# A change to a kernel

A Trainium2 kernel in Tile. Each change is traced through the code before it is run; then its result is given, and at the end why.

## The inputs

From the reference program:

~~~python
kernel_name = 'mk_xattn_ffn_d1_seqx_r8_18c863'
~~~

The reference program's inputs, by name, type and shape:

~~~text
x: float32 [8, 128, 512]
ctx_4096: float32 [8, 128, 512]
mask_1x1xSxS2_bk0: bool [1, 1, 128, 128]
L0_xattn_Wq: float32 [512, 4096]
L0_xattn_Wk: float32 [512, 1024]
L0_xattn_Wv: float32 [512, 1024]
L0_xattn_Wo: float32 [4096, 512]
L0_ffn_w1: float32 [1376, 512]
L0_ffn_w2: float32 [1376, 512]
L0_ffn_w3: float32 [512, 1376]
~~~

## The kernel

This version passes the check below.

~~~python
import math
from contextlib import ExitStack
import numpy as np
import concourse.bass as bass
import concourse.tile as tile
from concourse import mybir
from concourse.masks import make_identity
from concourse._compat import with_exitstack
F32 = mybir.dt.float32
F32R = mybir.dt.float32r
BF16 = mybir.dt.bfloat16
I32 = mybir.dt.int32
U8 = mybir.dt.uint8
AF = mybir.ActivationFunctionType
ALU = mybir.AluOpType
AX = mybir.AxisListType
P = 128
B, T, D = 8, 128, 512
NH, NKV, HD = 32, 8, 128
G = NH // NKV
H = 1376
KT = D // P
NHT = (H + P - 1) // P
EPS = 1e-5
ATTN_MULT = 0.08838834764831845
CAP = 30.0
BLK = 64
NF4 = np.array(
    [-1.0, -0.6961928009986877, -0.5250730514526367, -0.39491748809814453,
     -0.28444138169288635, -0.18477343022823334, -0.09105003625154495, 0.0,
     0.07958029955625534, 0.16093020141124725, 0.24611230194568634,
     0.33791524171829224, 0.44070982933044434, 0.5626170039176941,
     0.7229568362236023, 1.0], dtype=np.float32)
BOUNDS = (NF4[:-1] + NF4[1:]) * np.float32(0.5)
BIG = 2.0 ** 100
NEG = [i for i in range(15) if NF4[i] < 0]
POS = [i for i in range(15) if NF4[i + 1] > 0]
def tables():
    e = np.arange(0, HD, 2, dtype=np.float32)
    inv = (np.float32(1.0) / np.float32(10000.0) ** (e / np.float32(HD))).astype(np.float32)
    phase = np.arange(T, dtype=np.float32)[:, None] * inv[None, :]
    phase = np.tile(phase, (1, 2)).T
    cos, sin = np.cos(phase).astype(np.float32), np.sin(phase).astype(np.float32)
    sgn = sin.copy()
    sgn[:HD // 2] *= -1
    bias = np.array([np.nextafter(BOUNDS[i], np.float32(np.inf)) if i in NEG else -BOUNDS[i]
                     for i in range(15)] + [0], dtype=np.float32) * np.float32(BIG)
    return (np.ascontiguousarray(np.stack([cos, sgn])),
            np.ascontiguousarray(np.broadcast_to(bias, (P, 16))))
@with_exitstack
def block_kernel(ctx: ExitStack, tc: tile.TileContext, x, ctxt, mask, wq, wk, wv, wo, w1, w2, w3,
                 rope_tab, nf_bias, out):
    nc = tc.nc
    V, S, Q, E = nc.vector, nc.scalar, nc.gpsimd, nc.tensor
    cp = ctx.enter_context(tc.tile_pool(name="const", bufs=1))
    dram = ctx.enter_context(tc.tile_pool(name="dram", bufs=1, space=bass.MemoryType.DRAM))
    ps = ctx.enter_context(tc.tile_pool(name="ps", bufs=2, space=bass.MemoryType.PSUM))
    tp = ctx.enter_context(tc.tile_pool(name="tp", bufs=2))
    nf = ctx.enter_context(tc.tile_pool(name="nf", bufs=2))
    xp = ctx.enter_context(tc.tile_pool(name="xp", bufs=2))
    ctx.enter_context(tc.manual_schedule())
    def bank(tag, name):
        shape = [P, 1024 if tag == "pv" else 512]
        return ps.tile(shape, F32, tag=tag, name=name, bufs=2 if tag == "q" else 1)[:, :512]
    w12t_d = dram.tile([NHT, 2, P, 2, KT, P], F32, name="w12t_d")
    kr_d = dram.tile([NKV, 2, P, 512], F32, name="kr_d")
    v_d = dram.tile([NKV, P, B, HD], F32, name="v_d")
    dq3_d = dram.tile([P, 4 * H], F32, name="dq3_d")
    ident = cp.tile([P, P], F32, name="ident")
    make_identity(nc, ident)
    warm = bank("pv", "warm")
    for k in range(16):
        E.transpose(warm[:, k % 4 * P:(k % 4 + 1) * P], ident, ident)
    tab = cp.tile([P, 2, T], F32, name="tab")
    bias = cp.tile([P, 16], F32, name="bias")
    acc = [cp.tile([P, D], F32, name=f"acc{b}") for b in range(B)]
    def rsqrt(v, y, n, name):
        i = tp.tile([P, n], I32, tag="rs_i", name=f"i_{name}")
        t = tp.tile([P, n], F32, tag="rs_t", name=f"t_{name}")
        V.tensor_single_scalar(i, v.bitcast(I32), 1, op=ALU.logical_shift_right)
        V.tensor_scalar(y.bitcast(I32), i, -1.0, float(0x5F3759DF), ALU.mult, ALU.add)
        for _ in range(3):
            V.tensor_tensor(t, y, y, ALU.mult)
            V.scalar_tensor_tensor(t, t, -0.5, v, ALU.mult, ALU.mult)
            V.scalar_tensor_tensor(y, t, 1.5, y, ALU.add, ALU.mult)
    class LayerNorm:
        def __init__(self, bs, name):
            self.bs, self.name = list(bs), name
            self.mv = tp.tile([P, len(self.bs), 2], F32, tag="ln_mv", name=f"mv_{name}")
        def sums(self, b):
            st = tp.tile([P, 6], F32, tag="ln_st", name=f"st_{self.name}_{b}")
            V.bn_stats(st, acc[b])
            V.bn_aggr(self.mv[:, self.bs.index(b)], st)
        def finish(self):
            n = len(self.bs)
            self.y = tp.tile([P, n], F32, tag="ln_y", name=f"y_{self.name}")
            v = tp.tile([P, n], F32, tag="ln_v", name=f"v_{self.name}")
            V.tensor_single_scalar(v, self.mv[:, :, 1], EPS, op=ALU.add)
            rsqrt(v, self.y, n, self.name)
        def rows(self, b, tag="xn"):
            i = self.bs.index(b)
            xn = tp.tile([P, D], F32, tag=tag, name=f"xn_{self.name}_{b}")
            V.tensor_scalar(xn, acc[b], self.mv[:, i, 0:1], self.y[:, i:i + 1], ALU.subtract, ALU.mult)
            return xn
    def split(hi, lo, src, engine):
        S.copy(hi, src)
        engine.tensor_tensor(lo, src, hi, ALU.subtract)
    def transposed(hi, lo, src, name, tag):
        pt = bank(tag, f"pt_{name}")
        for k in range(KT):
            E.transpose(pt[:, k * P:(k + 1) * P], src[:, k * P:(k + 1) * P], ident)
        return lambda: split(hi, lo, pt.rearrange("p (k t) -> p k t", k=KT), V)
    def product(out, pairs):
        n = len(pairs)
        for i, ((ah, al), (bh, bl)) in enumerate(pairs):
            E.matmul(out, ah, bl, start=i == 0, stop=False)
            E.matmul(out, ah, bh, start=False, stop=False)
            E.matmul(out, al, bh, start=False, stop=i == n - 1)
    class Unit:
        def __init__(self, i):
            self.i, self.h, self.u = i, i if i < NHT else None, i - NHT
            self.n = 1024 if i < NHT else min(1024, 4 * H - self.u * 1024)
            self.nb = self.n // BLK
        def load(self):
            w = self.w = nf.tile([P, 1024], F32, tag="nf_w", name=f"w_{self.i}")[:, :self.n]
            if self.h is None:
                lo = self.u * 1024
                nc.sync.dma_start(w, w3.rearrange("(p e) h -> p (e h)", e=4)[:, lo:lo + self.n])
                return
            rows = slice(self.h * P, min(H, self.h * P + P))
            n = rows.stop - rows.start
            if n < P:
                Q.memset(w, 0.0)
            for j, src in enumerate((w1, w2)):
                nc.sync.dma_start(w[:n, j * D:(j + 1) * D], src[rows])
        def blocks(self, ap):
            return ap.rearrange("p (b k) -> p b k", k=BLK)
        def each(self, ap):
            return ap.unsqueeze(2).to_broadcast([P, self.nb, BLK])
        def scale(self):
            self.a = nf.tile([P, 16], F32, tag="nf_a", name=f"na_{self.i}")[:, :self.nb]
            r = self.r = nf.tile([P, 16], F32, tag="nf_r", name=f"nr_{self.i}")[:, :self.nb]
            V.tensor_reduce(self.a, self.blocks(self.w), AX.X, ALU.max, apply_absolute_value=True)
            V.tensor_single_scalar(r, self.a, 2.0 ** -126, op=ALU.max)
            V.reciprocal(r, r)
        def normalize(self):
            w = self.blocks(self.w)
            Q.tensor_tensor(w, w, self.each(self.r), ALU.mult)
        def bound(self, i):
            m = nf.tile([P, 1024], BF16, tag="nf_m", name=f"nm_{self.i}_{i}", bufs=3)[:, :self.n]
            up = i in POS
            S.activation(m, self.w, AF.Relu, bias=bias[:, i:i + 1], scale=BIG if up else -BIG)
            step = float(NF4[i + 1] - NF4[i])
            if i == NEG[-1]:
                self.c = ps.tile([P, 1024], F32, tag="c", name=f"nc_{self.i}", bufs=1)[:, :self.n]
                V.tensor_single_scalar(self.c, m, step, op=ALU.min)
            else:
                V.scalar_tensor_tensor(self.c, m, step, self.c, ALU.min,
                                       ALU.subtract if i == POS[0] else ALU.add)
        def finish(self):
            V.tensor_tensor(self.blocks(self.w), self.blocks(self.c), self.each(self.a), ALU.mult)
            if self.h is None:
                lo = self.u * 1024
                nc.sync.dma_start(dq3_d[:, lo:lo + self.n], self.w)
            else:
                fresh.extend(lambda tag, j=j: self.store(j, tag) for j in range(2))
        def store(self, j, tag):
            t = nf.tile([P, 2, KT, P], F32R, tag="nf_t", name=f"dqt_{self.h}_{j}")
            ready = transposed(t[:, 0], t[:, 1], self.w[:, j * D:(j + 1) * D], f"h{self.h}_{j}", tag)
            def later():
                ready()
                nc.sync.dma_start(w12t_d[self.h, j], t.bitcast(F32))
            stored.append(later)
    fresh, to_store, stored = [], [], []
    units = [Unit(i) for i in range(NHT + 6)]
    def quantize():
        for i, u in enumerate(units):
            for k, b in enumerate(NEG[::-1] + POS):
                u.bound(b)
                if i + 1 < len(units):
                    if k == 9 and i > 0:
                        units[i + 1].load()
                    if k == 12:
                        units[i + 1].scale()
                    if k == 13:
                        units[i + 1].normalize()
                if k == 14:
                    u.finish()
                yield
    stream = quantize()
    def pump(n):
        for _ in range(n):
            next(stream, None)
    def store(tag):
        if to_store:
            to_store.pop(0)(tag)
        to_store.extend(fresh)
        fresh.clear()
    def end_store():
        if stored:
            stored.pop()()
    def wide(name, pool=xp):
        return pool.tile([P, 2, KT, 512], F32R, tag="wide", name=name)
    wp = ctx.enter_context(tc.tile_pool(name="wp", bufs=2))
    a1 = ctx.enter_context(tc.tile_pool(name="a1", bufs=1))
    with ExitStack() as c1:
        xT = [wide(f"xT_{i}") for i in range(2)]
        cosq = a1.tile([P, T], F32, name="cosq")
        sgnq = a1.tile([P, T], F32, name="sgnq")
        mt = a1.tile([P, T], F32, name="mt")
        qr = {}
        raw_pool = []
        early = list(acc)
        def stage(src, shape, name):
            if early:
                raw = early.pop(0)
            else:
                raw = raw_pool[-1].tile([P, 512], F32, tag="raw", name=f"raw_{name}", bufs=3 if len(raw_pool) > 1 else 4)
            if len(shape) == 3:
                raw = raw.rearrange("p (k n) -> p k n", k=shape[1])
            nc.sync.dma_start(raw, src)
            return raw
        def columns(w, h, name):
            raw = stage(w[h], [P, KT, HD], name)
            t = wp.tile([P, 2, KT, HD], F32R, tag="wq", name=name, bufs=6)
            return t, lambda: split(t[:, 0], t[:, 1], raw, V if name == "wk_0" else Q)
        def rope(dst, src, cos, sgn, name, engine=None):
            hd = HD // 2
            every = lambda ap: ap.unsqueeze(1).to_broadcast([P, 4, T])
            src4 = src.rearrange("p (b t) -> p b t", t=T)
            c = tp.tile([P, 4, T], F32, tag="t1", name=f"rc_{name}")
            s = tp.tile([P, 4, T], F32, tag="t2", name=f"rs_{name}")
            S.copy(s[:hd], src4[hd:])
            S.copy(s[hd:], src4[:hd])
            V.tensor_tensor(c, src4, every(cos), ALU.mult)
            Q.tensor_tensor(s, s, every(sgn), ALU.mult)
            return lambda: (engine or Q).tensor_tensor(dst, c, s, ALU.add)
        wqt, todo = {}, {}
        def load_q(kv, g):
            wqt[kv, g], todo["q", kv, g] = columns(wq, kv * G + g, f"wq_{kv}_{g}")
        def q_proj(u, g):
            kv, half = divmod(u, 2)
            if g == 0:
                qr[u] = a1.tile([P, 4, G, T], F32, tag="qr", name=f"qr_{u}", bufs=2)
            pq = bank("q", f"pq_{u}_{g}")
            w, t = wqt[kv, g], xT[half]
            product(pq, [((w[:, 0, k], w[:, 1, k]), (t[:, 0, k], t[:, 1, k])) for k in range(KT)])
            return lambda: rope(qr[u][:, :, g, :], pq, cosq, sgnq, f"q{u}_{g}")
        with ExitStack() as c3:
            kv1 = c3.enter_context(tc.tile_pool(name="kv1", bufs=2))
            raw_pool.append(kv1)
            cT = [kv1.tile([P, KT, B * T], F32R, name=f"cT_{i}", bufs=1) for i in range(2)]
            wkt, wvt = {}, {}
            def load_c(half, k):
                cols = slice(half * 512, half * 512 + 512)
                raw = stage(ctxt[k * P:(k + 1) * P, cols], [P, 512], f"c_{half}_{k}")
                return lambda: split(cT[0][:, k, cols], cT[1][:, k, cols], raw, V)
            def load_v(j, k):
                raw = stage(wv[k * P:(k + 1) * P, j * 512:(j + 1) * 512], [P, 512], f"wv_{j}_{k}")
                if (j, k // 2) not in wvt:
                    wvt[j, k // 2] = kv1.tile([P, 2, 2, 512], F32R, tag="wv", name=f"wv_{j}_{k}", bufs=3)
                t = wvt[j, k // 2]
                return lambda: split(t[:, 0, k % 2], t[:, 1, k % 2], raw, (V, Q)[j])
            def load_k(kv, _):
                wkt[kv], later = columns(wk, kv, f"wk_{kv}")
                return later
            def load_first_q(g, _):
                load_q(0, g)
                return todo["q", 0, g]
            def k_proj(kv, half):
                cols = slice(half * 512, half * 512 + 512)
                pk = bank("q", f"pk_{kv}_{half}")
                w = wkt[kv]
                product(pk, [((w[:, 0, k], w[:, 1, k]), (cT[0][:, k, cols], cT[1][:, k, cols])) for k in range(KT)])
                def later():
                    kr = kv1.tile([P, 512], F32, tag="kr", name=f"kr_{kv}_{half}")
                    add = rope(kr.rearrange("p (b t) -> p b t", t=T), pk, tab[:, 0], tab[:, 1], f"k{kv}_{half}",
                               V if kv < 3 else Q)
                    def last():
                        add()
                        nc.sync.dma_start(kr_d[kv, half], kr)
                    return last
                return later
            def v_proj(j, b):
                own = slice(b * T, b * T + T)
                pv = bank(("pv", "wo")[b % 2], f"pvp_{j}_{b}")
                product(pv, [((cT[0][:, k, own], cT[1][:, k, own]),
                              (wvt[j, k // 2][:, 0, k % 2], wvt[j, k // 2][:, 1, k % 2])) for k in range(KT)])
                def later():
                    v = kv1.tile([P, 4, HD], F32, tag="v", name=f"v_{j}_{b}")
                    S.copy(v, pv.rearrange("p (a d) -> p a d", a=4))
                    return lambda: nc.sync.dma_start(
                        v_d[4 * j:4 * j + 4, :, b, :].rearrange("a p d -> p a d"), v)
                return later
            mk8 = a1.tile([P, T], U8, name="mk8")
            def masks():
                mf = tp.tile([P, P], F32, tag="xn", name="mf")
                V.tensor_copy(mf, mk8)
                ones = tp.tile([P, P], F32, tag="xn", name="ones")
                Q.memset(ones, 1.0)
                pm = bank("s", "pm")
                E.transpose(pm[:, :T], mf, ident)
                V.tensor_copy(mt, pm[:, :T])
                pa = bank("s", "pa")
                E.matmul(pa[:, :T], ones, mt, start=True, stop=True)
                some = tp.tile([P, T], F32, tag="t_some", name="some", bufs=1)
                V.tensor_single_scalar(some, pa[:, :T], 1.0, op=ALU.min)
                V.tensor_tensor(cosq, tab[:, 0], some, ALU.mult)
                V.tensor_tensor(sgnq, tab[:, 1], some, ALU.mult)
                V.tensor_scalar(some, some, -1.0, 1.0, ALU.mult, ALU.add)
                V.tensor_tensor(mt, mt, some, ALU.max)
            def normal(b):
                own = slice(b % 4 * T, b % 4 * T + T)
                return transposed(xT[b // 4][:, 0, :, own], xT[b // 4][:, 1, :, own], xn.pop(b), f"x{b}", "s")
            def first():
                units[0].scale()
                units[0].normalize()
            tiles = [("k", 0, 0), ("k", 1, 0), ("k", 2, 0), ("k", 0, 1), ("k", 1, 1), ("k", 2, 1),
                     ("v", 0, 0), ("v", 0, 1), ("k", 3, 0), ("v", 0, 2), ("k", 3, 1), ("v", 0, 3),
                     ("k", 4, 0), ("v", 0, 4), ("k", 4, 1), ("v", 0, 5), ("k", 5, 0), ("v", 0, 6),
                     ("k", 5, 1), ("v", 0, 7), ("k", 6, 0), ("k", 6, 1), ("k", 7, 0), ("v", 1, 0),
                     ("v", 1, 1), ("k", 7, 1)] + [("v", 1, b) for b in range(2, B)] + [("q", 0, g) for g in range(G)]
            make = {"k": k_proj, "v": v_proj, "q": q_proj}
            plan = [[] for _ in range(len(tiles) + 1)]
            def load_tab(*_):
                nc.sync.dma_start(tab, rope_tab.rearrange("c d t -> d c t"))
                return lambda: None
            load = {"t": load_tab, "k": load_k, "c": load_c, "v": load_v, "q": load_first_q}
            loads = [(-1, "k", 0, 0)] + [(-1, "c", 0, k) for k in range(KT)]
            loads += [(-1, "t", 0, 0), (-1, "k", 1, 0), (0, "k", 2, 0), (0, "c", 1, 0), (0, "c", 1, 1), (1, "c", 1, 2), (1, "c", 1, 3)]
            loads += [(2, "v", 0, 0), (2, "v", 0, 1), (3, "v", 0, 2), (3, "v", 0, 3), (5, "k", 3, 0), (9, "k", 4, 0)]
            loads += [(12, "k", 5, 0), (15, "k", 6, 0), (17, "v", 1, 0), (18, "v", 1, 1), (19, "k", 7, 0)]
            loads += [(20, "v", 1, 2), (21, "v", 1, 3)] + [(24 + 2 * g, "q", g, 0) for g in range(G)]
            ready = []
            def advance(n):
                while True:
                    while loads and (early or len(ready) < 4) and loads[0][0] < n + 7:
                        when, what, i, j = loads.pop(0)
                        ready.append((when, load[what](i, j)))
                    if not ready or ready[0][0] > n:
                        return
                    ready.pop(0)[1]()
            plan[2] += [lambda: nc.sync.dma_start(bias, nf_bias), units[0].load]
            plan[3] += [lambda: nc.sync.dma_start(mk8, mask)]
            plan[5] += [units[1].load]
            for b in range(B):
                plan[2 + b].append(lambda b=b: nc.sync.dma_start(acc[b], x[b]))
            ln = LayerNorm(range(B), "x")
            xn, turned = {}, {}
            advance(-1)
            for b in range(B):
                plan[10 + b].append(lambda b=b: ln.sums(b))
                plan[18 + 2 * b].append(lambda b=b: xn.update({b: ln.rows(b)}))
                plan[19 + 2 * b].append(lambda b=b: turned.update({b: normal(b)}))
                plan[20 + 2 * b].append(lambda b=b: turned[b]())
            plan[6].append(first)
            plan[8].append(masks)
            plan[17].append(ln.finish)
            evac, last = None, None
            for n, (what, i, j) in enumerate(tiles):
                done = evac() if evac else None
                evac = make[what](i, j)
                if last:
                    last()
                last = done
                advance(n)
                end_store()
                for f in plan[n]:
                    f()
                if n % 2 == 0 and n >= 20:
                    store("s")
                if n >= 8 and n != 17:
                    pump(1)
            last()
            evac()()
            for f in plan[len(tiles)]:
                f()
        at = c1.enter_context(tc.tile_pool(name="at", bufs=2))
        raw_pool.append(at)
        wot, krt, vt, em, aT, ad = {}, {}, {}, {}, {}, {}
        def load_o(kv, g):
            h = kv * G + g
            raw = stage(wo[h * HD:(h + 1) * HD], [P, D], f"wo_{kv}_{g}")
            t = wot[kv, g] = at.tile([P, 2, D], F32R, tag="wo", name=f"wo_{kv}_{g}", bufs=8)
            todo["o", kv, g] = lambda: split(t[:, 0], t[:, 1], raw, Q if kv else V)
        def load_kv(kv):
            for half in range(2):
                krt[kv, half] = at.tile([P, 512], F32, tag="kr", name=f"krt_{kv}_{half}", bufs=4)
                nc.sync.dma_start(krt[kv, half], kr_d[kv, half])
            vt[kv] = at.tile([P, B, HD + 1], F32, tag="v", name=f"vt_{kv}")
            nc.sync.dma_start(vt[kv][:, :, :HD], v_d[kv])
            Q.memset(vt[kv][:, :, HD:], 1.0)
        def where(i):
            u, bb = divmod(i, 4)
            return u, u // 2, (u % 2) * 4 + bb, bb
        def scores(i):
            u, kv, b, bb = where(i)
            pl = bank("s", f"pl_{i}")
            E.matmul(pl, krt[kv, u % 2][:, bb * T:(bb + 1) * T], qr[u][:, bb].rearrange("p g t -> p (g t)"),
                     start=True, stop=True)
            th = at.tile([P, 512], F32, tag="th", name=f"th_{i}", bufs=3)
            S.activation(th, pl, AF.Tanh, scale=ATTN_MULT / CAP)
            S.activation(th, th, AF.Exp, scale=CAP)
            em[i] = th.rearrange("p (g t) -> p g t", g=G)
            Q.tensor_tensor(em[i], em[i], mt.unsqueeze(1).to_broadcast([P, G, T]), ALU.mult)
        def values(i):
            u, kv, b, bb = where(i)
            ad[i] = at.tile([P, G, HD], F32, tag="ad", name=f"ad_{i}")
            pv = ps.tile([P, G, 256], F32, tag="pv", name=f"pv_{i}", bufs=1)
            for g in range(G):
                E.matmul(pv[:, g, :HD + 1], em[i][:, g], vt[kv][:, b], start=True, stop=True)
            rs = tp.tile([P, G], F32, tag="rs", name=f"rs_{i}")
            V.reciprocal(rs.unsqueeze(2), pv[:, :, HD:HD + 1])
            V.tensor_tensor(ad[i], pv[:, :, :HD], rs.unsqueeze(2).to_broadcast([P, G, HD]), ALU.mult)
        def turn(i):
            aT[i] = at.tile([P, 2, G, T], F32R, tag="aT", name=f"aT_{i}")
            transposed(aT[i][:, 0], aT[i][:, 1], ad[i].rearrange("p g d -> p (g d)"), f"a{i}", "q")()
        def project(i):
            u, kv, b, bb = where(i)
            po = bank("wo", f"po_{i}")
            product(po, [((aT[i][:, 0, g], aT[i][:, 1, g]), (wot[kv, g][:, 0], wot[kv, g][:, 1]))
                         for g in range(G)])
            V.tensor_tensor(acc[b], acc[b], po, ALU.add)
        load_kv(0)
        early.append(tp.tile([P, 512], F32, tag="xn", name="raw_wo_0"))
        for g in range(G):
            load_o(0, g)
        end_store()
        N = 2 * NKV * 4
        xT2 = {}
        def normal2(b, xn, tag):
            if b % 4 == 0:
                xT2[b // 4] = wide(f"xT2_{b // 4}")
            t = xT2[b // 4]
            own = slice(b % 4 * T, b % 4 * T + T)
            return transposed(t[:, 0, :, own], t[:, 1, :, own], xn, f"y{b}", tag)
        w12, hT, ups = {}, {}, []
        def load_w12(h):
            w12[h] = [wp.tile([P, 2, KT, P], F32R, tag="wq", name=f"w12_{h}_{j}", bufs=6) for j in range(2)]
            for j in range(2):
                nc.gpsimd.dma_start(w12[h][j], w12t_d[h, j])
        def gate_up(half, h, pool=None, between=None):
            t = xT2[half]
            pg, pu = bank("q", f"pg_{half}_{h}"), bank(("pv", "wo")[len(ups) % 2], f"pu_{half}_{h}")
            ups.append(h)
            def one(w, p):
                product(p, [((w[:, 0, k], w[:, 1, k]), (t[:, 0, k], t[:, 1, k])) for k in range(KT)])
            one(w12[h][0], pg)
            if between:
                between()
            one(w12[h][1], pu)
            if h % 4 == 0:
                shape, name = [P, min(4, NHT - h), 512], f"hT_{half}_{h}"
                if h == 0:
                    hT[half, 0] = a1.tile(shape, F32, tag="qr", name=name, bufs=2)
                else:
                    hT[half, h // 4] = pool.tile(shape, F32, tag="hT", name=name, bufs=4)
            def later():
                sg = tp.tile([P, 512], F32, tag="t1", name=f"sg_{half}_{h}")
                S.activation(sg, pg, AF.Silu)
                V.tensor_tensor(hT[half, h // 4][:, h % 4], sg, pu, ALU.mult)
            return later
        due = {0: [("o", 0, 0)], 1: [("o", 0, 1), ("o", 0, 2), ("o", 0, 3)]}
        xn = {}
        def turned(ks, tags):
            for f in [normal2(k, xn[k], tag) for k, tag in zip(ks, tags)]:
                f()
        for i in range(N):
            u, kv, b, bb = where(i)
            s8 = i % 8
            if kv + 1 < NKV:
                if s8 == 0:
                    load_kv(kv + 1)
                if s8 < 4:
                    load_q(kv + 1, s8)
                else:
                    load_o(kv + 1, s8 - 4)
                due.setdefault(i + (2 if i < 4 else 1), []).append(("q" if s8 < 4 else "o", kv + 1, s8 % 4))
            if 0 <= i - 3:
                project(i - 3)
            if i in (59, 61):
                ln = LayerNorm((i - 59, i - 58), f"y{i - 59}")
            if 59 <= i < 63:
                ln.sums(i - 59)
            store("s")
            if 0 <= i - 2 and i > 2:
                turn(i - 2)
            end_store()
            if i < 60:
                pump(1)
            later = [q_proj(u + 1, g)() for g in ({0: (0, 1), 1: (2,), 2: (3,), 3: ()}.get(i, (bb,)))
                      if u + 1 < 2 * NKV]
            if i == 2:
                turn(0)
            if 0 <= i - 1:
                values(i - 1)
            scores(i)
            for f in later:
                f()
            pump(2 if 1 < i < 58 else 1 if i < 60 else 0)
            if i in (60, 62):
                ln.finish()
                xn.update({k: ln.rows(k, ("xn", "t2")[k // 2]) for k in (i - 60, i - 59)})
            if i == 62:
                turned((0, 1), "qq")
            for k in due.pop(i, ()):
                todo[k]()
            if i >= 61:
                load_w12(i - 61)
        project(N - 3)
        turned((2,), "s")
        turn(N - 2)
        values(N - 1)
        turned((3,), "s")
        ln = LayerNorm((4, 5), "y1")
        ln.sums(4)
        ln.sums(5)
        project(N - 2)
        turn(N - 1)
        ln.finish()
        xn.update({k: ln.rows(k) for k in (4, 5)})
        ln = LayerNorm((6, 7), "y2")
        ln.sums(6)
        evac = gate_up(0, 0, between=lambda: project(N - 1))
        ln.sums(7)
        ln.finish()
        xn.update({k: ln.rows(k, "t2") for k in (6, 7)})
        evac()
        turned((4, 5), ("s", "wo"))
        evac = gate_up(0, 1)
        turned((6, 7), ("s", "pv"))
    f1 = ctx.enter_context(tc.tile_pool(name="f1", bufs=2))
    w3t, d3, hs = {}, {}, {}
    def load_w3(h):
        n = min(P, H - h * P)
        d3[h] = f1.tile([P, 4, P], F32, tag="o", name=f"d3_{h}", bufs=4)[:, :, :n]
        nc.sync.dma_start(d3[h], dq3_d.rearrange("p (e h) -> p e h", e=4)[:, :, h * P:h * P + n])
    def turn_w3(hs):
        ready = []
        both = ps.tile([P, 1024], F32, tag="c", name=f"pt3_{hs[0]}", bufs=1)
        for i, h in enumerate(hs):
            n = min(P, H - h * P)
            pool, tag, bufs = (f1, "w3t", 8) if h < 8 else (nf, "nf_t", 2) if h < 10 else (nf, "nf_w", 2)
            t = w3t[h] = pool.tile([P, 2, KT, P], F32R, tag=tag, name=f"w3t_{h}", bufs=bufs)
            pt = bank("s", f"pt3_{h}") if i == 2 else both[:, i * 512:i * 512 + 512]
            for e in range(4):
                E.transpose(pt[:n, e * P:(e + 1) * P], d3[h][:, e], ident)
            own = t.rearrange("p i k c -> p i (k c)")[:n].rearrange("p i (c e) -> p i c e", e=4)
            ready.append((own[:, 0], own[:, 1], pt[:n].rearrange("p (e c) -> p c e", e=4), V))
        for r in ready:
            split(*r)
    def split_h(b, i):
        n = min(4, NHT - 4 * i)
        t = hs[b, i] = wp.tile([P, 2, KT, P], F32R, tag="wq", name=f"hs_{b}_{i}", bufs=6)
        split(t[:, 0, :n], t[:, 1, :n], hT[b // 4, i][:, :, b % 4 * T:b % 4 * T + T], V)
    order = [(0, 2), (1, 0), (1, 1), (1, 2)] + [(half, h) for h in range(3, NHT) for half in range(2)]
    down = [(b, i) for b in range(B) for i in range(3)]
    last = len(order) - 1
    w3_at = {last - 3: (0, 1, 2), last - 2: (3, 4, 5), last - 1: (6, 7, 8), last: (9, 10)}
    for n, (half, h) in enumerate(order):
        evac()
        evac = gate_up(half, h, f1)
        if half == 1 and h + 3 < NHT:
            load_w12(h + 3)
        pump(0 if n < 1 else 4 if n % 4 == 1 else 3 if n < last - 4 else 10 ** 6)
        if n == last:
            for b, i in down[:3]:
                split_h(b, i)
        if n in w3_at:
            turn_w3(w3_at[n])
        for k in w3_at.get(n + 1, ()):
            load_w3(k)
    evac()
    for n, (b, i) in enumerate(down):
        if n + 3 < len(down):
            split_h(*down[n + 3])
        if i == 0:
            pairs = []
        for h in range(4 * i, min(NHT, 4 * i + 4)):
            m = min(P, H - h * P)
            t, s = w3t[h].rearrange("p i k c -> p i (k c)"), hs[b, i]
            pairs.append(((s[:m, 0, h % 4], s[:m, 1, h % 4]), (t[:m, 0], t[:m, 1])))
        if i == 2:
            o = f1.tile([P, D], F32, tag="o", name=f"o_{b}", bufs=4)
            parts = 2 if b == B - 1 else 1
            for j in range(parts):
                own = slice(j * D // parts, (j + 1) * D // parts)
                pd = bank("q", f"pd_{b}_{j}")
                product(pd[:, own], [(s, (th[:, own], tl[:, own])) for s, (th, tl) in pairs])
                V.tensor_tensor(o[:, own], acc[b][:, own], pd[:, own], ALU.add)
                nc.sync.dma_start(out[b][:, own], o[:, own])
_INS = ["x", "ctx_4096", "mask_1x1xSxS2_bk0", "L0_xattn_Wq", "L0_xattn_Wk", "L0_xattn_Wv",
        "L0_xattn_Wo", "L0_ffn_w1", "L0_ffn_w2", "L0_ffn_w3"]
def laid_out(name, a):
    if a.dtype == np.bool_:
        return a.reshape(a.shape[-2:])
    if name == "ctx_4096":
        return np.ascontiguousarray(a.reshape(B * T, D).T)
    if name in ("L0_xattn_Wq", "L0_xattn_Wk"):
        return np.ascontiguousarray(a.reshape(KT, P, -1, HD).transpose(2, 1, 0, 3))
    return a
def kernel(**inputs):
    import concourse.bacc as bacc
    from concourse.bass_utils import run_bass_kernel_spmd
    nc = bacc.Bacc("TRN2", target_bir_lowering=False, num_devices=1)
    arrays, args = {}, []
    for name in _INS:
        arrays[f"in_{name}"] = laid_out(name, np.ascontiguousarray(inputs[name]))
    arrays["in_rope"], arrays["in_bias"] = tables()
    for name, a in arrays.items():
        args.append(nc.dram_tensor(name, a.shape, mybir.dt.from_np(a.dtype), kind="ExternalInput").ap())
    args.append(nc.dram_tensor("out", (B, T, D), F32, kind="ExternalOutput").ap())
    with tile.TileContext(nc) as tc:
        block_kernel(tc, *args)
    r = run_bass_kernel_spmd(nc, [arrays], core_ids=[0])
    return r.results[0]["out"]
~~~

## The check

Each version is built for the chip and then run in the instruction-level simulator with its race detector on. The run must end, and the outputs must be finite and agree with the reference within bounds. A version can fail by a data race, a semaphore race, a deadlock, NaN or inf, wrong values, a read of memory that it has not written, or a refusal by the build. The simulator fills memory that was never written with NaN and refuses most reads of bytes that still belong to an earlier tile. Tile gives a tile its slot at its first write; tiles of one tag take their slots in the order in which the code first writes them, while other ready work may be reordered; a deadlock over slots is found when the kernel is built. The race detector takes semaphore waits and drains, with what follows from them, as order. Queue order serves between TensorE's matmuls and transposes, except in the row-tile case below; on another engine it does not order a compute instruction's write after an earlier compute instruction's read, whatever the distance. It also counts as data races, when nothing orders them, two engines on one PSUM bank and 32-partition quadrant, reads included; two matmuls from different row tiles of one tiling mode into one bank and quadrant; and two Pool instructions in which different Q7 cores both read or both write the same 16 partitions, the cores being counted from each operand's start partition. A wait on an engine's compute instruction covers its earlier compute instructions. Most reads of SBUF or PSUM bytes last written under another tensor's name are refused, padding included.

## Change 1, to the kernel above

~~~diff
--- before.py
+++ after.py
@@ -48,7 +48,7 @@
     return (np.ascontiguousarray(np.stack([cos, sgn])),
             np.ascontiguousarray(np.broadcast_to(bias, (P, 16))))
 @with_exitstack
-def block_kernel(ctx: ExitStack, tc: tile.TileContext, x, ctxt, mask, wq, wk, wv, wo, w1, w2, w3,
+def block_kernel(ctx: ExitStack, tc: tile.TileContext, x, ctxt, mask, wq, wk, wv, wo, w1, w2, w3, w12t,
                  rope_tab, nf_bias, out):
     nc = tc.nc
     V, S, Q, E = nc.vector, nc.scalar, nc.gpsimd, nc.tensor
@@ -65,6 +65,7 @@
     w12t_d = dram.tile([NHT, 2, P, 2, KT, P], F32, name="w12t_d")
     kr_d = dram.tile([NKV, 2, P, 512], F32, name="kr_d")
     v_d = dram.tile([NKV, P, B, HD], F32, name="v_d")
+    scale_d = dram.tile([2, 2, 8, NHT * P], F32, name="scale_d")
     dq3_d = dram.tile([P, 4 * H], F32, name="dq3_d")
     ident = cp.tile([P, P], F32, name="ident")
     make_identity(nc, ident)
@@ -116,72 +117,124 @@
             E.matmul(out, ah, bl, start=i == 0, stop=False)
             E.matmul(out, ah, bh, start=False, stop=False)
             E.matmul(out, al, bh, start=False, stop=i == n - 1)
+    def scales(a, r, w):
+        V.tensor_reduce(a, blocks(w), AX.X, ALU.max, apply_absolute_value=True)
+        V.tensor_single_scalar(r, a, 2.0 ** -126, op=ALU.max)
+        V.reciprocal(r, r)
+    def blocks(ap):
+        return ap.rearrange("p (b k) -> p b k", k=BLK)
     class Unit:
-        def __init__(self, i):
-            self.i, self.h, self.u = i, i if i < NHT else None, i - NHT
-            self.n = 1024 if i < NHT else min(1024, 4 * H - self.u * 1024)
-            self.nb = self.n // BLK
-        def load(self):
-            w = self.w = nf.tile([P, 1024], F32, tag="nf_w", name=f"w_{self.i}")[:, :self.n]
-            if self.h is None:
-                lo = self.u * 1024
-                nc.sync.dma_start(w, w3.rearrange("(p e) h -> p (e h)", e=4)[:, lo:lo + self.n])
-                return
-            rows = slice(self.h * P, min(H, self.h * P + P))
-            n = rows.stop - rows.start
-            if n < P:
-                Q.memset(w, 0.0)
-            for j, src in enumerate((w1, w2)):
-                nc.sync.dma_start(w[:n, j * D:(j + 1) * D], src[rows])
-        def blocks(self, ap):
-            return ap.rearrange("p (b k) -> p b k", k=BLK)
-        def each(self, ap):
-            return ap.unsqueeze(2).to_broadcast([P, self.nb, BLK])
-        def scale(self):
-            self.a = nf.tile([P, 16], F32, tag="nf_a", name=f"na_{self.i}")[:, :self.nb]
-            r = self.r = nf.tile([P, 16], F32, tag="nf_r", name=f"nr_{self.i}")[:, :self.nb]
-            V.tensor_reduce(self.a, self.blocks(self.w), AX.X, ALU.max, apply_absolute_value=True)
-            V.tensor_single_scalar(r, self.a, 2.0 ** -126, op=ALU.max)
-            V.reciprocal(r, r)
-        def normalize(self):
-            w = self.blocks(self.w)
-            Q.tensor_tensor(w, w, self.each(self.r), ALU.mult)
+        def tile(self, tag, name, dtype=F32, bufs=2):
+            return nf.tile([P, 1024], dtype, tag=tag, name=f"{name}_{self.name}", bufs=bufs)[:, :self.n]
         def bound(self, i):
-            m = nf.tile([P, 1024], BF16, tag="nf_m", name=f"nm_{self.i}_{i}", bufs=3)[:, :self.n]
+            m = self.tile("nf_m", f"nm_{i}", BF16, 3)
             up = i in POS
             S.activation(m, self.w, AF.Relu, bias=bias[:, i:i + 1], scale=BIG if up else -BIG)
             step = float(NF4[i + 1] - NF4[i])
             if i == NEG[-1]:
-                self.c = ps.tile([P, 1024], F32, tag="c", name=f"nc_{self.i}", bufs=1)[:, :self.n]
+                self.c = ps.tile([P, 1024], F32, tag="c", name=f"nc_{self.name}", bufs=1)[:, :self.n]
                 V.tensor_single_scalar(self.c, m, step, op=ALU.min)
             else:
                 V.scalar_tensor_tensor(self.c, m, step, self.c, ALU.min,
                                        ALU.subtract if i == POS[0] else ALU.add)
+    class Down(Unit):
+        def __init__(self, u):
+            self.name, self.cols = f"w3_{u}", slice(u * 1024, min(4 * H, u * 1024 + 1024))
+            self.n = self.cols.stop - self.cols.start
+        def load(self):
+            self.w = self.tile("nf_w", "w")
+            nc.sync.dma_start(self.w, w3.rearrange("(p e) h -> p (e h)", e=4)[:, self.cols])
+        def normalize(self):
+            self.a, r = (nf.tile([P, 16], F32, tag=f"nf_{t}", name=f"n{t}_{self.name}")[:, :self.n // BLK]
+                         for t in "ar")
+            scales(self.a, r, self.w)
+            Q.tensor_tensor(blocks(self.w), blocks(self.w), r.unsqueeze(2).to_broadcast([P, self.n // BLK, BLK]),
+                            ALU.mult)
+        def begin(self):
+            pass
         def finish(self):
-            V.tensor_tensor(self.blocks(self.w), self.blocks(self.c), self.each(self.a), ALU.mult)
-            if self.h is None:
-                lo = self.u * 1024
-                nc.sync.dma_start(dq3_d[:, lo:lo + self.n], self.w)
-            else:
-                fresh.extend(lambda tag, j=j: self.store(j, tag) for j in range(2))
-        def store(self, j, tag):
-            t = nf.tile([P, 2, KT, P], F32R, tag="nf_t", name=f"dqt_{self.h}_{j}")
-            ready = transposed(t[:, 0], t[:, 1], self.w[:, j * D:(j + 1) * D], f"h{self.h}_{j}", tag)
+            V.tensor_tensor(blocks(self.w), blocks(self.c), self.a.unsqueeze(2).to_broadcast([P, self.n // BLK, BLK]),
+                            ALU.mult)
+            nc.sync.dma_start(dq3_d[:, self.cols], self.w)
+    class Up(Unit):
+        def __init__(self, j, i):
+            self.name, self.j, self.i = f"w{j + 1}_{i}", j, i
+            self.rows = slice(256 * i, min(NHT * P, 256 * i + 256))
+            self.r = self.rows.stop - self.rows.start
+            self.n = KT * self.r
+        def scale(self, t):
+            s = self.tile("nf_s", f"s{t}")
+            for half in range(2):
+                src = scale_d[t, self.j, half::2, self.rows]
+                nc.sync.dma_start(s[half * BLK:(half + 1) * BLK].rearrange("p (k h) -> p k h", k=KT),
+                                  src.unsqueeze(0).to_broadcast([BLK, KT, self.r]))
+            return s
+        def load(self):
+            self.w = self.tile("nf_w", "w")
+            own = slice(self.rows.start, min(H, self.rows.stop))
+            if own != self.rows:
+                Q.memset(self.w, 0.0)
+            nc.sync.dma_start(self.w.rearrange("p (k h) -> p k h", k=KT)[:, :, :own.stop - own.start],
+                              w12t[self.j].rearrange("k p h -> p k h")[:, :, own])
+            self.s = self.scale(1)
+        def normalize(self):
+            Q.tensor_tensor(self.w, self.w, self.s, ALU.mult)
+        def begin(self):
+            self.s = self.scale(0)
+        def finish(self):
+            V.tensor_tensor(self.w, self.c, self.s, ALU.mult)
+            for h in range(self.rows.start // P, self.rows.stop // P):
+                fresh.append(lambda h=h: self.store(h))
+        def store(self, h):
+            t = nf.tile([P, 2, KT, P], F32R, tag="nf_t", name=f"dqt_{h}_{self.j}")
+            own = slice(h * P - self.rows.start, h * P - self.rows.start + P)
+            split(t[:, 0], t[:, 1], self.w.rearrange("p (k h) -> p k h", k=KT)[:, :, own], Q)
+            nc.sync.dma_start(w12t_d[h, self.j], t.bitcast(F32))
+            kept.add((h, self.j))
+    class Scales:
+        def __init__(self, h):
+            self.h = h
+        def load(self):
+            self.w = nf.tile([P, 2 * D], F32, tag="nf_t", name=f"ws_{self.h}")
+            rows = slice(self.h * P, min(H, self.h * P + P))
+            n = rows.stop - rows.start
+            if n < P:
+                Q.memset(self.w, 0.0)
+            for j, w in enumerate((w1, w2)):
+                nc.sync.dma_start(self.w[:n, j * D:(j + 1) * D], w[rows])
+        def find(self):
+            self.s = nf.tile([P, 2, 16], F32, tag="nf_ar", name=f"ar_{self.h}")
+            scales(self.s[:, 0], self.s[:, 1], self.w)
+            fresh.append(self.turn)
+        def turn(self):
+            pt = bank("s", f"pt_ar_{self.h}")[:2 * 16, :P]
+            E.transpose(pt, self.s.rearrange("p t b -> p (t b)"), ident)
             def later():
-                ready()
-                nc.sync.dma_start(w12t_d[self.h, j], t.bitcast(F32))
+                t = nf.tile([2 * 16, P], F32, tag="nf_st", name=f"art_{self.h}")
+                S.copy(t, pt)
+                nc.sync.dma_start(scale_d.rearrange("t j b h -> (t j b) h")[:, self.h * P:(self.h + 1) * P], t)
             stored.append(later)
-    fresh, to_store, stored = [], [], []
-    units = [Unit(i) for i in range(NHT + 6)]
+    pumped=[]
+    fresh, to_store, stored, kept = [], [], [], set()
+    downs = [Down(u) for u in range(6)]
+    units = downs + [Up(j, i) for i in range((NHT + 1) // 2) for j in range(2)]
+    both = [Scales(h) for h in range(NHT)]
     def quantize():
         for i, u in enumerate(units):
             for k, b in enumerate(NEG[::-1] + POS):
                 u.bound(b)
+                if i < len(downs):
+                    mine = both[2 * i:2 * i + 2]
+                    for n, s in enumerate(mine):
+                        if k == 1 + 6 * n:
+                            s.load()
+                        if k == 6 + 6 * n:
+                            s.find()
+                if k == 2:
+                    u.begin()
                 if i + 1 < len(units):
-                    if k == 9 and i > 0:
+                    if k == 8 and i > 0:
                         units[i + 1].load()
-                    if k == 12:
-                        units[i + 1].scale()
                     if k == 13:
                         units[i + 1].normalize()
                 if k == 14:
@@ -191,9 +244,10 @@
     def pump(n):
         for _ in range(n):
             next(stream, None)
-    def store(tag):
+            pumped.append(0) if len(pumped)<270 else 0
+    def store():
         if to_store:
-            to_store.pop(0)(tag)
+            to_store.pop(0)()
         to_store.extend(fresh)
         fresh.clear()
     def end_store():
@@ -312,9 +366,6 @@
             def normal(b):
                 own = slice(b % 4 * T, b % 4 * T + T)
                 return transposed(xT[b // 4][:, 0, :, own], xT[b // 4][:, 1, :, own], xn.pop(b), f"x{b}", "s")
-            def first():
-                units[0].scale()
-                units[0].normalize()
             tiles = [("k", 0, 0), ("k", 1, 0), ("k", 2, 0), ("k", 0, 1), ("k", 1, 1), ("k", 2, 1),
                      ("v", 0, 0), ("v", 0, 1), ("k", 3, 0), ("v", 0, 2), ("k", 3, 1), ("v", 0, 3),
                      ("k", 4, 0), ("v", 0, 4), ("k", 4, 1), ("v", 0, 5), ("k", 5, 0), ("v", 0, 6),
@@ -353,7 +404,7 @@
                 plan[18 + 2 * b].append(lambda b=b: xn.update({b: ln.rows(b)}))
                 plan[19 + 2 * b].append(lambda b=b: turned.update({b: normal(b)}))
                 plan[20 + 2 * b].append(lambda b=b: turned[b]())
-            plan[6].append(first)
+            plan[6].append(units[0].normalize)
             plan[8].append(masks)
             plan[17].append(ln.finish)
             evac, last = None, None
@@ -367,10 +418,10 @@
                 end_store()
                 for f in plan[n]:
                     f()
-                if n % 2 == 0 and n >= 20:
-                    store("s")
+                if n % 2 == 0 and n > 8:
+                    store()
                 if n >= 8 and n != 17:
-                    pump(1)
+                    pump(2 if n in (10, 14, 24, 28, 30) else 1)
             last()
             evac()()
             for f in plan[len(tiles)]:
@@ -436,6 +487,7 @@
             return transposed(t[:, 0, :, own], t[:, 1, :, own], xn, f"y{b}", tag)
         w12, hT, ups = {}, {}, []
         def load_w12(h):
+            print('LOADW', h, {(h, 0), (h, 1)} <= kept, len(pumped), sorted(kept)[-3:])
             w12[h] = [wp.tile([P, 2, KT, P], F32R, tag="wq", name=f"w12_{h}_{j}", bufs=6) for j in range(2)]
             for j in range(2):
                 nc.gpsimd.dma_start(w12[h][j], w12t_d[h, j])
@@ -482,7 +534,7 @@
                 ln = LayerNorm((i - 59, i - 58), f"y{i - 59}")
             if 59 <= i < 63:
                 ln.sums(i - 59)
-            store("s")
+            store()
             if 0 <= i - 2 and i > 2:
                 turn(i - 2)
             end_store()
@@ -497,7 +549,7 @@
             scores(i)
             for f in later:
                 f()
-            pump(2 if 1 < i < 58 else 1 if i < 60 else 0)
+            pump(2 if 1 < i < 59 else 1 if i < 60 else 0)
             if i in (60, 62):
                 ln.finish()
                 xn.update({k: ln.rows(k, ("xn", "t2")[k // 2]) for k in (i - 60, i - 59)})
@@ -556,13 +608,16 @@
     order = [(0, 2), (1, 0), (1, 1), (1, 2)] + [(half, h) for h in range(3, NHT) for half in range(2)]
     down = [(b, i) for b in range(B) for i in range(3)]
     last = len(order) - 1
+    w12_at = {1: 3, 2: 4, 5: 5, 7: 6, 9: 7, 11: 8, 13: 9, 15: 10}
     w3_at = {last - 3: (0, 1, 2), last - 2: (3, 4, 5), last - 1: (6, 7, 8), last: (9, 10)}
     for n, (half, h) in enumerate(order):
         evac()
         evac = gate_up(half, h, f1)
-        if half == 1 and h + 3 < NHT:
-            load_w12(h + 3)
-        pump(0 if n < 1 else 4 if n % 4 == 1 else 3 if n < last - 4 else 10 ** 6)
+        pump(0 if n < 1 else 4 if n % 2 == 1 else 3 if n < last - 4 else 10 ** 6)
+        for _ in range(2):
+            store()
+        if n in w12_at:
+            load_w12(w12_at[n])
         if n == last:
             for b, i in down[:3]:
                 split_h(b, i)
@@ -606,6 +661,7 @@
     arrays, args = {}, []
     for name in _INS:
         arrays[f"in_{name}"] = laid_out(name, np.ascontiguousarray(inputs[name]))
+    arrays["in_w12t"] = np.ascontiguousarray(np.stack([np.asarray(inputs[f"L0_ffn_w{j}"]).T.reshape(KT, P, H) for j in (1, 2)]))
     arrays["in_rope"], arrays["in_bias"] = tables()
     for name, a in arrays.items():
         args.append(nc.dram_tensor(name, a.shape, mybir.dt.from_np(a.dtype), kind="ExternalInput").ap())
~~~

### Trace

1. The diff in order.
   - The signature gains `w12t`.
   - DRAM gains `scale_d` [2,2,8,1408].
   - `Unit` becomes a base for `Down` (w3, 6 units) and `Up` (w1/w2 transposed, 12 units). `Scales` (11 heads) finds absmax and reciprocals.
   - New tags in `nf`: `nf_s`, `nf_ar`, `nf_st`. `nf_t` is shared by `ws_*` and `dqt_*`. `turn` uses PSUM bank "s".
   - `quantize` is reordered to w3 first, with `load` moved to k == 8. `pump` counts and `store()` loses its tag.
   - The tile loop stores at even n > 8 and pumps 2 at five values of n.
   - `load_w12` prints. The attention loop pumps 2 up to i = 58.
   - The FFN loop has a new pump rate, two stores per turn, and `w12_at` for the loads.
   - The host builds `in_w12t`.

2. Arguments. `arrays` receives the `_INS` names, then `in_w12t`, `in_rope`, `in_bias`. The signature reads `w3, w12t, rope_tab, nf_bias`, so they match. `in_w12t` is [2,4,128,1376], and `w12t[self.j].rearrange("k p h -> p k h")` gives [128,4,1376]. The slice for i = 5 is 1280..1376, 96 columns. `if own != self.rows: Q.memset` writes the remaining columns first. This closes.

3. Does the scale index match the transposed layout? `scales` on `ws` gives 16 blocks, 8 per weight, and the tile's free order (t, 16) becomes (t j b) = 32 partitions after the transpose. In `Up`, partition p of chunk k is column 128k + p, block 2k + (p >= 64). `scale_d[t, self.j, half::2, self.rows]` yields exactly b = half + 2k, broadcast over 64 partitions. t = 1 is the reciprocal used by `normalize`; t = 0 is absmax used by `finish`. The arithmetic closes.

4. Is `scale_d` written before its first read? `NEG` has 7 entries and `POS` has 8, so a unit is 15 steps. Heads 2i and 2i+1 are found at k = 6 and k = 12 of unit i. Head 10 is found in unit 5 at k = 6, step 82. The first `Up.load` is unit 5, k = 8, step 84, and reads only heads 0 and 1, whose turns were queued in unit 0. Head 10 is read by unit 16's load at step 234, tens of iterations after its turn. Closed.

5. Bank "s". In the tile loop an x transpose is made at odd n = 19 + 2b and evacuated in `plan[20+2b]`, which runs before `store()` at that even n. `end_store()` at n + 1 evacuates the scale transpose before the next `normal`. In attention, `store()`, `end_store()` and `scores(i)` follow in that order. The [32,128] PSUM result is copied by ScalarE, and GpSimd touches only SBUF in the new split. Closed.

6. Space in bytes.
   - const: 512 + 1024 + 64 + 16384 = 17984.
   - tp: 2*(6144 + 256) + 512 = 13312.
   - nf: 8192 + 256 + 6144 + 8192 + 8192 (`nf_s`) + 256 + 1024 = 32256.
   - xp 32768, wp 24576, a1 1536 + 16384 + 128 = 18048.
   - Subtotal 138944.
   - kv1: 32768 + 8192 + 4096 + 24576 + 4096 = 73728, total 212672.
   - at: 6144 + 32768 + 8192 + 8256 + 6144 + 4096 + 8192 = 73792, total 212736.
   - f1: 8192 + 32768 + 32768 = 73728.

   The Trainium skill's SBUF page gives 224 KiB less 16 KiB of descriptor scratch, about 208 KiB = 212992. The tightest phase leaves at most 256 bytes. It fits, narrowly.

7. Slots. `nf_s`: s1(u), s0(u), s1(u+1), s0(u+1) alternate. s1(u+1) at k = 8 takes the slot of s1(u), last read by `normalize`, and s0(u+1) follows `finish` of u. `nf_w`: unit 17 loads at step 249 over unit 15's tile, finished at step 240. Its two stores must be issued before that; step 9 dates them.

8. Who writes `w12t_d[h, j]` before `load_w12(h)` reads it? Steps are counted by `pump`. The tile loop has 6+6+6+6+2+6+4 = 36 tiles. n = 8..35 without 17 is 27 pumps, plus 5 extra, giving 32. Attention adds 60 from `pump(1)`, 57*2 = 114 for i = 2..58, and 3 for i = 0, 1, 59, giving 177. The total is 209 at entry to the FFN loop.

   Units 6 and 7 (heads 0, 1) finish at 105 and 120. Units 8 and 9 (heads 2, 3) finish at 135 and 150. Heads 4, 5 finish at 165 and 180. Heads 6, 7 finish at 195 and 210. Heads 8, 9 finish at 225 and 240. Head 10 finishes at 255 for w1 and 270 for w2. Loads of heads 0..2 at i = 61..63 are therefore safe.

9. FFN trips. n = 0 pumps 0; odd n pump 4; even n pump 3 while n < 15.
   - n=1: 213, loads head 3. n=2: 216, loads head 4. Both are written.
   - Unit 13 finished at 210, within n=1. The two `store()` calls emit head 6, and n=2 emits head 7. The load of head 6 at n=7 is fine.
   - n=3: 220; n=5: 227; n=7: 234; n=9: 241. Unit 15 finishes at 240, head 8 is stored at n=9 and head 9 at n=10. Loads at n=11 and n=13 are fine, and the slot question of step 7 closes, since 249 falls in n=12 or later (248 at n=11, 251 at n=12).
   - n=13: 255. Unit 16 finishes and (10, 0) is stored.
   - n=15: 262. `w12_at` holds `15: 10`, so `load_w12(10)` runs.

10. Is `w12t_d[10, 1]` written at that point? Its only writer is `nc.sync.dma_start(w12t_d[h, self.j], t.bitcast(F32))` in `Up(1, 5).store(10)`. That is queued by `finish` at step 270. `order` has 4 + 16 = 20 entries, so last = 19, and the flush `10 ** 6` is first taken at even n = 16. At n=15 the branch `4 if n % 2 == 1` wins. Eight steps are missing. The count rechecks as 209 + 8*4 + 7*3 = 262. The pump and both stores precede the load in the same trip, but the pump reaches only step 262, so neither helps.

11. Can an automatic dependency save it? Dependencies follow traced accesses. The read of `w12t_d[10, 1]` is traced before its only write, so the write is ordered behind the read, never ahead. The region has no earlier writer. `nc.gpsimd.dma_start(w12[h][j], w12t_d[h, j])` with h = 10, j = 1 reads DRAM that nothing has filled, and `gate_up(0, 10)` at n = 18 then feeds it to the matmuls. The diff's own print would show False for h = 10.

12. Remaining places. `w3t_8` takes `nf_t` at n = 18, after the (10, 1) store at n = 16. The prints and `pumped` list emit no instruction.

13. Weighing. The unwritten read in step 10 is certain on every schedule. The margin of at most 256 bytes is only a possible build refusal and adds up to a fit. The expected failure is a read of never-written memory. Should the simulator only propagate the fill, the same fault would appear as NaN.

Verdict before the run: it reads memory that it has not written, or goes out of bounds (chance of passing: 4 in 100).

### Result

The version produced NaN or inf.

~~~text
NonfiniteError: w12t_d_74 has 131072 nan elements, 100%
~~~

## Trying a fix

Step 10 found it: 131072 = 128 * 2 * 4 * 128 is one `w12t_d[h, j]` slab, wholly NaN, and only (10, 1) is loaded before its store. `15: 10` set it off; the load must follow the flush, whose trip n=16 still precedes the use at n=18.

~~~diff
--- before.py
+++ after.py
@@ -609,5 +609,5 @@
     down = [(b, i) for b in range(B) for i in range(3)]
     last = len(order) - 1
-    w12_at = {1: 3, 2: 4, 5: 5, 7: 6, 9: 7, 11: 8, 13: 9, 15: 10}
+    w12_at = {1: 3, 2: 4, 5: 5, 7: 6, 9: 7, 11: 8, 13: 9, 16: 10}
     w3_at = {last - 3: (0, 1, 2), last - 2: (3, 4, 5), last - 1: (6, 7, 8), last: (9, 10)}
     for n, (half, h) in enumerate(order):
~~~

At n=16 the pump reaches step 270; the first `store()` queues (10, 1) and the second emits it, before `load_w12(10)`. The six `wq` slots still suffice, since head 7 is last used at n=13 and `split_h` comes at n=19. No space is added. The residual risk is a race or value fault that the NaN hid, such as in the new Pool work or scale broadcasts; a pass is likelier. Chance of passing: 80 in 100.

The patched version passed the check.

The pass confirms that a load of head 10 at n=16 reads a filled piece, and that no second failure lay behind the NaN in this check; the patched version was not run on a chip. The patch cures the fault. It gives up one trip of lead: the load now precedes its use at n=18 by two trips, not three. No other entry of `w12_at` needs mending by the count.

## Why change 1 failed

The rule comes from the code: the read is traced before the only write, and an automatic dependency can tie a read only to writes traced earlier. Before the change the units of `w1` and `w2` came first; the eleventh finished at step 165, inside attention, so every piece was stored before the FFN loop loaded it. A chip would be harmed too, since the matmuls of head 10 would take whatever that DRAM held.

The trace in hindsight. The forecast was right about the event, and step 10 decided it; the count of steps 8 and 9 holds. Step 11 named the piece and step 13 the alternative that occurred: the fill surfaced as NaN and was not refused as an unwritten read. The result settles that doubt. It also shows that the build accepted the space totalled in step 6. Step 11's ordering of the write behind the read rests on traced order and fits the result. The pass of the patched version, which moved only the load, bears out the date that step 10 gives to the missing write.

To carry over. When a producer is advanced by a counted generator and consumers sit at fixed loop indices, total the steps at each consumer's trip, the last one above all, and compare them with the step that issues the only write of what it reads.
